# A change to a kernel

A Trainium2 kernel in raw Bass. Each change is traced through the code before it is run; then its result is given, and at the end why.

## The inputs

From the reference program:

~~~python
kernel_name = 'mk_vit_tower_cls_d4_tok_img1024_r4_e944b1'
~~~

The reference program's inputs, by name, type and shape:

~~~text
x: float32 [8, 256, 256, 1]
cls_tok: float32 [1, 1, 256]
L0_tok_Wa: float32 [1024, 1]
L0_tok_ba: float32 [1]
L0_tok_Wd1: float32 [3072, 3]
L0_tok_bd1: float32 [3]
L0_tok_Wd2: float32 [12288, 3]
L0_tok_bd2: float32 [3]
L0_tok_Wd3: float32 [49152, 3]
L0_tok_bd3: float32 [3]
L0_attn_Wk: float32 [64, 256]
L0_attn_Wv: float32 [64, 256]
L0_attn_Wq: float32 [64, 256]
L0_attn_Wg: float32 [1, 256]
L0_attn_bg: float32 [1]
L0_attn_Wo: float32 [256, 64]
L0_ffn_norm_scale: float32 [256]
L0_ffn_w_router: float32 [8, 256]
L0_ffn_w_up: float32 [8, 1024, 256]
L0_ffn_w_down: float32 [8, 256, 512]
L1_attn_Wq_down: float32 [256, 1024]
L1_attn_Wk_down: float32 [256, 1024]
L1_attn_Wv_down: float32 [256, 1024]
L1_attn_Wq_up_c: float32 [64, 8]
L1_attn_Wq_up_e: float32 [64, 8]
L1_attn_Wk_up_c: float32 [64, 8]
L1_attn_Wk_up_e: float32 [64, 8]
L1_attn_Wv_up: float32 [64, 16]
L1_attn_Wc: float32 [256, 256]
L1_ffn_w_router: float32 [16, 256]
L1_ffn_gate_up_proj: float32 [16, 256, 1024]
L1_ffn_down_proj: float32 [16, 512, 256]
L1_ffn_w_gate: float32 [512, 256]
L1_ffn_w_up: float32 [512, 256]
L1_ffn_w_down: float32 [256, 512]
L2_attn_Win_f: float32 [1024, 256]
L2_attn_convw_f: float32 [512, 4]
L2_attn_convb_f: float32 [512]
L2_attn_Wx_f: float32 [80, 512]
L2_attn_Wdt_f: float32 [512, 16]
L2_attn_bdt_f: float32 [512]
L2_attn_Alog_f: float32 [512, 32]
L2_attn_Dp_f: float32 [512]
L2_attn_Wout_f: float32 [256, 512]
L2_attn_ln_g_f: float32 [256]
L2_attn_ln_b_f: float32 [256]
L2_attn_Win_b: float32 [1024, 256]
L2_attn_convw_b: float32 [512, 4]
L2_attn_convb_b: float32 [512]
L2_attn_Wx_b: float32 [80, 512]
L2_attn_Wdt_b: float32 [512, 16]
L2_attn_bdt_b: float32 [512]
L2_attn_Alog_b: float32 [512, 32]
L2_attn_Dp_b: float32 [512]
L2_attn_Wout_b: float32 [256, 512]
L2_attn_ln_g_b: float32 [256]
L2_attn_ln_b_b: float32 [256]
L2_attn_Wfuse: float32 [256, 512]
L2_attn_bfuse: float32 [256]
L2_ffn_gate_w: float32 [8, 256]
L2_ffn_down_w: float32 [8, 64, 256]
L2_ffn_down_b: float32 [8, 64]
L2_ffn_up_w: float32 [8, 256, 64]
L2_ffn_up_b: float32 [8, 256]
L3_attn_W_Q: float32 [256, 256]
L3_attn_W_K: float32 [256, 256]
L3_attn_W_V: float32 [256, 256]
L3_attn_W_K_prime: float32 [256, 256]
L3_attn_W_O: float32 [256, 256]
L3_attn_alpha: float32 []
L3_ffn_router_w: float32 [32, 256]
L3_ffn_router_b: float32 [32]
L3_ffn_weights1: float32 [32, 256, 64]
L3_ffn_bias1: float32 [32, 64]
L3_ffn_weights2: float32 [32, 64, 256]
L3_ffn_bias2: float32 [32, 256]
~~~

## The kernel

This version passes the check below. Parts that the changes do not touch are left out, as marked.

~~~python
from contextlib import ExitStack
import numpy as np
import concourse.bass as bass
from concourse import mybir
F32 = mybir.dt.float32
BF16 = mybir.dt.bfloat16
U32 = mybir.dt.uint32
ALU = mybir.AluOpType
ACT = mybir.ActivationFunctionType
AX = mybir.AxisListType.X
P = 128
B = 8
D = 256
# ... lines 14 to 26 left out
class Link:
    def __init__(self, eng, sem):
        self.eng, self.sem, self.i, self.per, self.k, self.done = eng, sem, None, 0, 0, 0
    def __call__(self, ins):
        ins.then_inc(self.sem, 1)
        self.k += 1
        at = self.done + self.k
        self.eng.wait_ge(self.sem, at if self.i is None else self.i * self.per + at)
    def enter(self, i, per):
        self.done, self.k, self.i, self.per = self.done + self.k, 0, i, per
    def leave(self, rounds):
        assert self.k == self.per, (self.k, self.per)
        self.done, self.k, self.i = self.done + rounds * self.per, 0, None
# ... lines 40 to 55 left out
def section_constants(nc, k, cls_tok):
    with nc.Block() as block:
# ... lines 58 to 62 left out
        def _(dve):
# ... lines 64 to 68 left out
            nc.vector.memset(k.ident[:], 0.0).then_inc(k.const_set, 1)
        @block.gpsimd
        def _(pool):
            pool.wait_ge(k.const_set, 1)
            nc.gpsimd.affine_select(out=k.ident[:], in_=k.ident[:], compare_op=ALU.not_equal, fill=1.0,
                                    base=0, pattern=[[-1, P]], channel_multiplier=1).then_inc(k.const_set, 1)
            pool.wait_ge(k.const_set, 2)
def section_tokens(nc, k, img, wa, wd, tok_b):
# ... lines 77 to 79 left out
    G = 32
    open_section(nc, k, "tokens")
    with ExitStack() as ctx:
        sb = lambda name, shape: ctx.enter_context(nc.sbuf_tensor("tok_" + name, shape, F32))
# ... lines 84 to 95 left out
        ex = sb("ex", [P, 20])
# ... lines 97 to 102 left out
        sigs = img_in, w_in, dots, summed, logits, exped, rec_done, out_done, tok_in = tuple(
            signal(nc, k.sems, "tok_" + n) for n in ("img_in", "w_in", "dots", "summed", "logits", "exped", "rec_done", "out_done", "tok_in"))
        with nc.Block() as block:
            @block.sync
            def _(sp):
                sp.dma_start(pix[:], img).then_inc(img_in, 16)
                for g in range(4):
                    for l in (1, 2, 3):
                        sp.dma_start(w[l][G * g:G * g + G], wd[l]).then_inc(w_in, 16)
                    sp.dma_start(wca[G * g:G * g + G], wa).then_inc(w_in, 16)
                sp.dma_start(bias[:], tok_b.partition_broadcast(P)).then_inc(w_in, 16)
# ... lines 114 to 125 left out
            def _(act):
                act.wait_ge(logits, 1)
                nc.scalar.activation(ex[:], lg[:], ACT.Exp).then_inc(exped, 1)
            @block.vector
            def _(dve):
# ... lines 131 to 156 left out
                dve.wait_ge(w_in, 16 * 17)
                for j, l in enumerate((3, 2, 1)):
                    n = 3 * cols[l] * rows[l]
                    for bb in range(BB):
                        for s in range(3):
                            at = j * 6 + bb * 3 + s
# ... lines 163 to 172 left out
                nc.vector.tensor_tensor(lg[:, 0:18].rearrange("p (l b s) -> p l b s", b=BB, s=3),
                                        sums[:, 0:18].rearrange("p (l b s) -> p l b s", b=BB, s=3),
                                        bias[:, 0:9].rearrange("p (l s) -> p l s", s=3).unsqueeze(2).broadcast_to([P, 3, BB, 3]),
# ... lines 176 to 178 left out
                ex3 = ex[:, 0:18].rearrange("p (g s) -> p g s", s=3)
                link(nc.vector.tensor_reduce(mx[:], lg3, AX, ALU.max))
                nc.vector.tensor_tensor(lg3, lg3, mx[:].unsqueeze(2).broadcast_to([P, 6, 3]), ALU.subtract).then_inc(logits, 1)
                dve.wait_ge(exped, 1)
                nc.vector.tensor_scalar(ex[:, 18:20], ex[:, 18:20], 1.0, None, ALU.add)
                link(nc.vector.tensor_reduce(den[:], ex3, AX, ALU.add))
                nc.vector.reciprocal(ex[:, 18:20], ex[:, 18:20])
                link(nc.vector.reciprocal(den[:], den[:]))
                link(nc.vector.tensor_tensor(ex3, ex3, den[:].unsqueeze(2).broadcast_to([P, 6, 3]), ALU.mult))
                link(nc.vector.tensor_scalar_mul(ex[:], ex[:], 0.5))
                for bb in range(BB):
                    nc.vector.tensor_scalar_mul(low[3][:, bb], low[3][:, bb], ex[:, 18 + bb:19 + bb])
                    for j, l in enumerate((3, 2, 1)):
                        for s in range(3):
                            at = j * 6 + bb * 3 + s
                            last = nc.vector.tensor_scalar_mul(det[l][:, bb, s], det[l][:, bb, s], ex[:, at:at + 1])
# ... lines 195 to 216 left out
def layer_norm(nc, k, block, first=0):
    sq, rstd, ps = [k.ln_sq, k.ln_cen], k.ln_rstd, k.ln_ps
    def tensor(pe, use=None):
# ... lines 220 to 233 left out
        for i in range(first, B):
# ... lines 235 to 237 left out
            if use and i >= 2:
                use(i - 2)
        if use:
            use(B - 2)
            use(B - 1)
# ... lines 243 to 261 left out
    def vector(dve, use=None):
        def center(i):
            dve.wait_ge(k.ln_mean, i - first + 1)
            nc.vector.tensor_tensor(k.x[:, :, i, :], k.h[:, :, i, :], ps[:, 0, 0:T].unsqueeze(1).broadcast_to([P, C, T]), ALU.subtract).then_inc(k.ln_cent, 1)
        def normalize(i):
            dve.wait_ge(k.ln_std, i - first + 1)
            nc.vector.tensor_tensor(k.x[:, :, i, :], k.x[:, :, i, :], rstd[:].unsqueeze(1).broadcast_to([P, C, T]), ALU.mult).then_inc(k.ln_free, 1)
        dve.sem_inc(k.ln_free, 1 + first)
        center(first)
        for i in range(first, B):
# ... lines 272 to 274 left out
            if use:
                dve.wait_ge(k.ln_free, i + 2)
                use(i)
    return tensor, scalar, vector
def section_memory(nc, k, wqv, wk, wg, bg, wo):
# ... lines 280 to 284 left out
    with ExitStack() as ctx:
        sb = lambda name, shape: ctx.enter_context(nc.sbuf_tensor("mem_" + name, shape, F32))
# ... lines 287 to 299 left out
        names = ("w_in w_ready z_done exp_gate gate_one log_gate cum_set turned ccol_set qv_done qv_out keys_done keys_out spread cols decays masked "
                 "scored weighed readed reads_out out_done outed").split()
        s = {n: signal(nc, k.sems, "mem_" + n) for n in names}
        ln_tensor, ln_scalar, ln_vector = layer_norm(nc, k, None)
        with nc.Block() as block:
            @block.sync
            def _(sp):
                for dst, src in ((w_g[:], wg), (nbg[:], bg.partition_broadcast(P)), (w_qv[:], wqv), (w_k[:], wk), (w_o[:], wo)):
                    sp.dma_start(dst, src).then_inc(s["w_in"], 16)
                clear_stale(sp, k)
            @block.gpsimd
            def _(pool):
                for i in range(B):
                    pool.wait_ge(s["decays"], i + 1)
                    for t in range(2):
                        part = dec[:, i % 2, t * T:t * T + P]
                        ins = nc.gpsimd.affine_select(out=part, in_=part, compare_op=ALU.is_ge, fill=0.0, base=0,
                                                      pattern=[[1, P]], channel_multiplier=-1)
                    ins.then_inc(s["masked"], 1)
            @block.tensor
            def _(pe):
# ... lines 321 to 341 left out
                def spread(i):
                    if i == 0:
                        pe.wait_ge(s["cum_set"], 1)
                        pe.wait_ge(k.ln_free, B + 1)
                        for t in range(2):
                            ins = nc.tensor.transpose(p_o[:, 0, t * B:t * B + B], cum[:, t * P:t * P + P], k.ident[0:B, 0:B])
# ... lines 348 to 377 left out
                pe.wait_ge(s["w_in"], 16 * 5)
# ... lines 379 to 428 left out
            def _(dve):
# ... lines 430 to 446 left out
                link(nc.vector.tensor_copy(pick[:], k.ident[0:B, 0:B].unsqueeze(2).broadcast_to([B, B, P])))
                dve.wait_ge(s["w_in"], 16 * 5)
                nc.vector.tensor_copy(w_gd[:, :, 0:B * B:B + 1], w_g[:].unsqueeze(2).broadcast_to([P, C, B]))
# ... lines 450 to 467 left out
        close_section(k, s.values())
HEADS, DH, G, J4 = 16, 16, 4, 4
U = B * G
RING, NB, NE = 3, 6, 4
def attention_slots(A, fold):
    n = {}
    def use(*key):
        n[key] = len(n)
    if fold:
        for m in range(3):
            for c in range(C):
                use("fold", m, c)
    for u in range(-2, U + 2):
        i, g = u // G, u % G
        for a in range(A):
            for jp in range(2):
                if 0 <= u + 1 < U:
                    use("s1", u + 1, a, jp)
                if 0 <= u < U:
                    use("s2", u, a, 1 - jp)
                if a == 0 and jp == 0 and u + 2 < U:
                    use("q", u + 2)
                    use("k", u + 2)
                    if (u + 2) % G == 0:
# ... lines 492 to 498 stand in the diff
        if 0 <= u < U and g == 3:
            use("lt", i)
        if u >= G and g == 0:
            use("lo", i - 1)
        if u >= G and g == 1:
            use("le", i - 1)
            use("w", i - 1)
        if 0 <= u + 1 < U:
# ... lines 507 to 512 stand in the diff
    QS = 2 if rope else 1
    MR = 24 if rope else 16
    SW = 384 if causal else 512
    open_section(nc, k, tag)
    with ExitStack() as ctx:
        sb = lambda name, shape, dt=F32: ctx.enter_context(nc.sbuf_tensor(tag + "_" + name, shape, dt))
        ps = lambda name, shape: ctx.enter_context(nc.psum_tensor(tag + "_" + name, shape, F32))
        wq, wk = sb("wq", [P, QS, C, G * P]), sb("wk", [P, A, C, G * P])
        wv, wo = sb("wv", [P, C, D]), sb("wo", [P, G, D])
        q, kk = sb("q", [P, NB, T]), sb("k", [P, NB, A, T])
        va, vr = sb("va", [P, 2, 2, HEADS, 32]), sb("vr", [HEADS, 2, D])
        vlb = sb("vlb", [HEADS, 2, G, J4, 32])
        xl = sb("xl", [P, 2, C, HEADS])
        qb, kb = sb("qb", [P, 2, G, HEADS]), sb("kb", [P, 2, A, G, HEADS])
        mxr = sb("mxr", [P, A, J4, 2])
        mp = sb("mp", [P, 2, 2, J4, 32])
        ex = sb("ex", [P, NE, 2, SW])
        pl = sb("pl", [HEADS, 2, A, 256])
        os_, rc = sb("os", [P, 2, A, 256]), sb("rc", [P, 2, A, 256])
# ... lines 532 to 538 stand in the diff
        mlq, nlq, slq = sb("mlq", [HEADS, A]), sb("nlq", [HEADS, 2, A]), sb("slq", [HEADS, A])
        plq, pn = sb("plq", [HEADS, A, T]), sb("pn", [HEADS, T])
        pt_, lm = sb("pt", [P, 3, HEADS]), sb("lm", [HEADS, G, J4, 32])
# ... lines 542 to 548 stand in the diff
        order = attention_slots(A, fold)
        def done(eng, *key):
            eng.wait_ge(s["done"], order[key] + 1)
        def read_out(eng, *key):
            eng.wait_ge(free[order[key] % RING], order[key] // RING + 1)
        def bank(*key):
            return ring[:, order[key] % RING]
        def released(ins, *key):
# ... lines 557 to 562 left out
        eye16 = k.ident[0:HEADS, 0:HEADS]
        with nc.Block() as block:
            @block.sync
            def _(sp):
                ld = lambda dst, src: sp.dma_start(dst, src).then_inc(s["w_in"], 16)
# ... lines 568 to 579 left out
                ld(maskf[:], con["mask"])
# ... lines 581 to 587 left out
            def _(pool):
                def last_token(i):
                    pool.wait_ge(k.ln_free, i + 2)
                    if i >= 2:
                        read_out(pool, "v", i - 2)
                    nc.gpsimd.tensor_copy(xl[:, i % 2], k.x[:, :, i, T - 1:T].broadcast_to([P, C, HEADS])).then_inc(s["xl_in"], 1)
                def last_value(i):
                    read_out(pool, "v", i)
                    if i >= 2:
                        pool.wait_ge(s["av_done"], (i - 1) * G * A)
                    nc.gpsimd.tensor_tensor(vlb[:, i % 2, :, :, 0:DH], vr[:, i % 2].rearrange("p (g j d) -> p g j d", j=J4, d=DH),
                                            eye16.rearrange("p (g j) -> p g j", j=J4).unsqueeze(3).broadcast_to([HEADS, G, J4, DH]), ALU.mult).then_inc(s["vl_in"], 1)
                def last_columns(u):
                    i, g = u // G, u % G
                    if i >= 2:
                        read_out(pool, "lq", i - 2)
                        if A == 2:
                            read_out(pool, "lk", u - 2 * G)
                    read_out(pool, "q", u)
                    read_out(pool, "k", u)
                    hs = slice(J4 * g, J4 * g + J4)
                    ins = nc.gpsimd.tensor_tensor(qb[:, i % 2, g, hs], bm[:], q[:, u % NB, T - 1:T].broadcast_to([P, J4]), ALU.mult)
                    if A == 2:
# ... lines 611 to 616 stand in the diff
                    i, g = u // G, u % G
                    if g == 0:
                        if i + 1 < B:
                            last_token(i + 1)
# ... lines 621 to 626 stand in the diff
                def take(*key):
                    n = order[key]
                    assert n == taken[0], (key, n, taken[0])
                    taken[0] += 1
                    if n >= RING:
                        pe.wait_ge(free[n % RING], n // RING)
                    return ring[:, n % RING]
                def given(ins):
                    ins.then_inc(s["done"], 1)
                ln_tensor(pe)
                pe.wait_ge(s["w_in"], 16 * n_in)
                pe.wait_ge(k.ln_free, B + 1)
                if fold:
                    for m, (at, wide) in enumerate(((0, 64), (64, 32), (96, DH))):
                        for c in range(C):
                            dst = take("fold", m, c)
                            for h in range(HEADS):
                                per = BANK // wide
                                ins = nc.tensor.matmul(dst[:, h // per, h % per * wide:h % per * wide + wide], fd[:, m, h, c * P:c * P + P], fu[:, at:at + wide], start=True, stop=True)
                            given(ins)
                    for m in range(3):
                        for c in range(C):
                            read_out(pe, "fold", m, c)
                pe.wait_ge(s["built"], 1)
                def project(u):
# ... lines 652 to 663 left out
                    if g == 0:
# ... lines 665 to 668 left out
                        pe.wait_ge(s["xl_in"], i + 1)
                        for c in range(C):
                            ins = nc.tensor.matmul(dst[0:HEADS, 1, 0:D], xl[:, i % 2, c, :], wv[:, c, :], start=(c == 0), stop=(c == C - 1))
                        given(ins)
                def scores(u, a, jp):
                    row, col = 0 <= u + 1 < U, 0 <= u < U
                    if row:
                        read_out(pe, "q", u + 1)
                        read_out(pe, "k", u + 1)
                        dst1 = take("s1", u + 1, a, jp)
                    if col:
# ... lines 680 to 704 stand in the diff
                        given(ins2)
                def last_key_columns(u):
                    i, g = u // G, u % G
                    dst = take("lc", u)
                    pe.wait_ge(s["kb_in"], u + 1)
                    for a in range(A):
                        for t in range(2):
                            n = (a * 2 + t) * J4
                            ins = nc.tensor.matmul(dst[:, 0, n:n + J4], q[:, u % NB, t * P:t * P + P], kb[:, i % 2, a, g, J4 * g:J4 * g + J4], start=True, stop=True)
                    given(ins)
                def maxima(u):
                    dst = take("m", u)
                    pe.wait_ge(s["mp_in"], u + 1)
                    for t in range(2):
                        ins = nc.tensor.matmul(dst[:, 0, t * P:t * P + P], mp[:, u % 2, t].rearrange("p j w -> p (j w)"), cst[:, NEGI, :], start=True, stop=True)
                    given(ins)
                def last_key_rows(u):
                    i, g = u // G, u % G
                    dst = take("lk", u)
                    read_out(pe, "m", u)
# ... lines 725 to 727 left out
                def values(u, a):
                    i, g = u // G, u % G
                    ua = u * A + a
                    if ua >= 2:
                        pe.wait_ge(s["os_in"], ua - 1)
                    dst = po[:, ua % 2]
                    if A == 2:
                        read_out(pe, "lk", u)
# ... lines 736 to 750 stand in the diff
                    dst = take("d", u)
                    pe.wait_ge(s["os_in"], (u + 1) * A)
                    for a in range(A):
                        ins = nc.tensor.matmul(dst[:, 0, a * 256:a * 256 + 256], cst[:, SEL, :], os_[:, u % 2, a, :], start=True, stop=True)
                    given(ins)
                def last_query(i):
                    dst = take("lq", i)
                    pe.wait_ge(s["kb_in"], (i + 1) * G)
                    for a in range(A):
                        for g in range(G):
                            ins = nc.tensor.matmul(dst[0:HEADS, a, 0:T], qb[:, i % 2, g, :], kk[:, (i * G + g) % NB, a, :], start=(g == 0), stop=(g == G - 1))
                    given(ins)
                def last_turn(i):
                    dst = take("lt", i)
                    pe.wait_ge(s["pn_in"], i + 1)
# ... lines 766 to 769 left out
                def last_out(i):
                    dst = take("lo", i)
                    read_out(pe, "lt", i)
                    for t in range(2):
                        nc.tensor.matmul(dst[0:HEADS, 0, 0:D], pt_[:, t, :], va[:, i % 2, t, :, 0:DH], start=(t == 0), stop=False)
                    given(nc.tensor.matmul(dst[0:HEADS, 0, 0:D], pt_[0:1, 2, :], vr[0:1, i % 2, :], start=False, stop=True))
                def last_spread(i):
                    dst = take("le", i)
                    read_out(pe, "lo", i)
# ... lines 779 to 781 left out
                def outward(i):
                    dst = take("w", i)
                    read_out(pe, "le", i)
                    pe.wait_ge(s["og_in"], (i + 1) * G)
# ... lines 786 to 789 left out
                for u in range(-2, U + 2):
                    i, g = u // G, u % G
                    for a in range(A):
                        scores(u, a, 0)
                        if a == 0 and u + 2 < U:
                            project(u + 2)
                        if a and 0 <= u < U:
                            values(u, a - 1)
# ... lines 798 to 804 stand in the diff
                    if 0 <= u < U and g == 3:
                        last_turn(i)
                    if u >= G and g == 0:
                        last_out(i - 1)
                    if u >= G and g == 1:
                        last_spread(i - 1)
# ... lines 811 to 820 stand in the diff
                ln_scalar(act)
                act.wait_ge(s["built"], 1)
                def take_projections(u):
                    i, g = u // G, u % G
                    if A == 2:
                        done(act, "q", u)
                        released(nc.scalar.copy(q[:, u % NB, :], bank("q", u)[:, 0, 0:T]), "q", u)
                        done(act, "k", u)
                        for a in range(A):
                            ins = nc.scalar.activation(kk[:, u % NB, a, :], bank("k", u)[:, a, 0:T], ACT.Identity, bias=ind[:, a:a + 1])
                        released(ins, "k", u)
                    if g == 0:
                        done(act, "v", i)
                        if A == 2 and i >= 2:
                            act.wait_ge(s["vl_in"], i - 1)
                        if i >= 2:
                            read_out(act, "lo", i - 2)
                        nc.scalar.copy(va[:, i % 2, :, :, 0:DH], bank("v", i)[:, 0, :].rearrange("p (t h d) -> p t h d", t=2, d=DH))
                        released(nc.scalar.copy(vr[:, i % 2, :], bank("v", i)[0:HEADS, 1, 0:D]), "v", i)
                def weigh(u, a, jp):
                    ua = u * A + a
                    done(act, "s2", u, a, jp)
                    if ua >= 2:
                        act.wait_ge(s["av_done"], ua - 1)
                    released(nc.scalar.activation(ex[:, (ua * 2 + 1 - jp) % NE], bank("s2", u, a, jp)[:, :, 0:SW], ACT.Exp, scale=scale), "s2", u, a, jp)
                def take_values(u, a):
                    ua = u * A + a
                    act.wait_ge(s["av_done"], ua + 1)
                    if u >= 2:
                        act.wait_ge(s["og_in"], u - 1)
                    nc.scalar.copy(os_[:, u % 2, a, :], po[:, ua % 2, 0:256]).then_inc(s["os_in"], 1)
                def invert(u):
                    done(act, "d", u)
                    if u >= 2:
                        act.wait_ge(s["og_in"], u - 1)
                    r = rc[:, u % 2].rearrange("p a t -> p (a t)")
                    nc.scalar.activation(r, bank("d", u)[:, 0, 0:A * 256], ACT.Ln).then_inc(s["log_in"], 1)
                    act.wait_ge(s["log_in"], u + 1)
                    released(nc.scalar.activation(r, r, ACT.Exp, scale=-1.0), "d", u)
                def weigh_last_query(i):
                    done(act, "lq", i)
                    act.wait_ge(s["nlq_in"], i + 1)
# ... lines 863 to 865 left out
                def weigh_last_key(u):
                    done(act, "lk", u)
                    if u >= 2:
                        act.wait_ge(s["av_done"], (u - 1) * A)
                    released(nc.scalar.activation(pl[:, u % 2].rearrange("p a t -> p (a t)"), bank("lk", u)[0:HEADS, 0, :], ACT.Exp, scale=scale), "lk", u)
                for u in range(-2, U + 2):
                    i, g = u // G, u % G
                    for a in range(A):
                        if 0 <= u < U:
                            weigh(u, a, 1)
                        if a == 0 and u + 2 < U:
                            take_projections(u + 2)
                        if a and 0 <= u < U:
# ... lines 879 to 889 stand in the diff
            @block.vector
            def _(dve):
                link = Link(dve, k.dve_link)
                for tile in (mp, qb, kb, vlb, lm, bm):
                    ins = nc.vector.memset(tile[:], 0.0)
                link(ins)
                nc.vector.memset(va[:, :, :, :, DH:32], 1.0)
                for j in range(J4):
# ... lines 898 to 908 stand in the diff
                ln_vector(dve)
                if fold:
                    for m in range(3):
                        for c in range(C):
                            done(dve, "fold", m, c)
                            src = bank("fold", m, c)
                            if m == 0:
                                for hh in range(2):
# ... lines 917 to 924 left out
                def take_projections(u):
                    b = u % NB
                    done(dve, "q", u)
                    src = bank("q", u)
                    nc.vector.tensor_tensor(t1[:], src[:, 1, 0:T], rp[:, 1, :], ALU.mult)
                    link(nc.vector.tensor_tensor(q[:, b, :], src[:, 0, 0:T], rp[:, 0, :], ALU.mult))
                    released(nc.vector.tensor_tensor(q[:, b, :], q[:, b, :], t1[:], ALU.add), "q", u)
                    done(dve, "k", u)
                    released(nc.vector.scalar_tensor_tensor(out=kk[:, b, 0, :], in0=bank("k", u)[:, 0, 0:T], scalar=ind[:, 2:3], in1=rp[:, 2, :], op0=ALU.add, op1=ALU.mult), "k", u)
                def row_maxima(u, a, jp):
                    done(dve, "s1", u, a, jp)
                    src = bank("s1", u, a, jp)
                    js = slice(2 * jp, 2 * jp + 2)
# ... lines 938 to 945 stand in the diff
                    if causal and jp:
                        read_out(dve, "s1", u, a, jp)
                        dve.sem_inc(s["mp_in"], 1)
                def with_last_key(u):
                    done(dve, "lc", u)
                    read_out(dve, "s1", u, A - 1, 1)
                    if u >= 2:
                        read_out(dve, "m", u - 2)
                    for a in range(A):
                        ins = nc.vector.tensor_tensor(mp[:, u % 2, :, :, MR + a], mxr[:, a].rearrange("p j t -> p t j"),
                                                      bank("lc", u)[:, 0, a * 2 * J4:(a + 1) * 2 * J4].rearrange("p (t j) -> p t j", t=2), ALU.max)
                    released(ins, "lc", u)
                    read_out(dve, "lc", u)
                    dve.sem_inc(s["mp_in"], 1)
                def lower_query(u):
                    done(dve, "m", u)
                    released(nc.vector.tensor_tensor(q[:, u % NB, 0:256], q[:, u % NB, 0:256], bank("m", u)[:, 0, 0:256], ALU.add), "m", u)
                def scale_values(u):
                    i, g = u // G, u % G
                    read_out(dve, "d", u)
                    o, r = os_[:, u % 2], rc[:, u % 2]
                    dst = og[:, i % 2, g, 0:256]
                    if A == 1:
                        nc.vector.tensor_tensor(dst, o[:, 0, :], r[:, 0, :], ALU.mult).then_inc(s["og_in"], 1)
                    else:
                        if u:
                            dve.wait_ge(s["og_in"], u)
                        nc.vector.scalar_tensor_tensor(out=t1[:, 0:256], in0=o[:, 0, :], scalar=al[:, 0:1], in1=r[:, 0, :], op0=ALU.mult, op1=ALU.mult)
                        link(nc.vector.scalar_tensor_tensor(out=dst, in0=o[:, 1, :], scalar=al[:, 1:2], in1=r[:, 1, :], op0=ALU.mult, op1=ALU.mult))
                        nc.vector.tensor_tensor(dst, dst, t1[:, 0:256], ALU.add).then_inc(s["og_in"], 1)
                def last_query_max(i):
                    done(dve, "lq", i)
                    link(nc.vector.tensor_reduce(mlq[:], bank("lq", i)[0:HEADS, 0:A, 0:T], AX, ALU.max))
                    nc.vector.tensor_scalar(nlq[:, i % 2, :], mlq[:], -scale, None, ALU.mult).then_inc(s["nlq_in"], 1)
                def last_query_norm(i):
                    read_out(dve, "lq", i)
                    link(nc.vector.tensor_reduce(slq[:], plq[:], AX, ALU.add))
                    link(nc.vector.reciprocal(slq[:], slq[:]))
                    if A == 1:
                        nc.vector.tensor_scalar(pn[:], plq[:, 0, :], slq[:, 0:1], None, ALU.mult).then_inc(s["pn_in"], 1)
                    else:
                        link(nc.vector.tensor_tensor(slq[:], slq[:], al[0:HEADS, :], ALU.mult))
                        link(nc.vector.tensor_scalar(pn[:], plq[:, 0, :], slq[:, 0:1], None, ALU.mult))
                        nc.vector.scalar_tensor_tensor(out=pn[:], in0=plq[:, 1, :], scalar=slq[:, 1:2], in1=pn[:], op0=ALU.mult, op1=ALU.add).then_inc(s["pn_in"], 1)
                def take_turned(i):
                    done(dve, "lt", i)
# ... lines 992 to 994 left out
                def take_last_out(i):
                    done(dve, "lo", i)
                    released(nc.vector.tensor_tensor(lm[:, :, :, 0:DH], bank("lo", i)[0:HEADS, 0, 0:D].rearrange("p (g j d) -> p g j d", j=J4, d=DH),
                                                     eye16.rearrange("p (g j) -> p g j", j=J4).unsqueeze(3).broadcast_to([HEADS, G, J4, DH]), ALU.mult), "lo", i)
                def take_last_spread(i):
                    done(dve, "le", i)
                    released(nc.vector.tensor_copy(og[:, i % 2, :, T - 1], bank("le", i)[:, 0, 0:G]), "le", i)
                def add(i):
                    done(dve, "w", i)
                    released(nc.vector.tensor_tensor(k.h[:, :, i, :], k.h[:, :, i, :], bank("w", i)[:, :, 0:T], ALU.add), "w", i)
                for u in range(-2, U + 2):
                    i, g = u // G, u % G
                    for a in range(A):
                        for jp in range(2):
                            if 0 <= u + 1 < U:
                                row_maxima(u + 1, a, jp)
                            if a == 0 and jp == 0 and rope and u + 2 < U:
                                take_projections(u + 2)
                    if A == 2 and 0 <= u + 1 < U:
# ... lines 1014 to 1020 stand in the diff
                    if 0 <= u < U and g == 3:
                        take_turned(i)
                    if u >= G and g == 0:
                        take_last_out(i - 1)
                    if u >= G and g == 1:
                        take_last_spread(i - 1)
# ... lines 1027 to 1032 stand in the diff
NQ_ = 8
QN = NS_ // NQ_
TU = T + KC - 1
def section_mamba(nc, k, con, dirs, bfuse, normed=0):
    UN = 2 * B
    L = T - 1
    open_section(nc, k, "mamba")
    with ExitStack() as ctx:
        sb = lambda name, shape, dt=F32: ctx.enter_context(nc.sbuf_tensor("ssm_" + name, shape, dt))
        ps = lambda name, shape: ctx.enter_context(nc.psum_tensor("ssm_" + name, shape, F32))
        w_in, w_x = sb("win", [P, C, 2 * DI]), sb("wx", [P, DJ, 2 * NS_ + RK])
# ... lines 1044 to 1055 left out
        eyeb = sb("eyeb", [3 * NS_, NS_], BF16)
# ... lines 1057 to 1065 left out
        py = ps("py", [P, 2, BANK])
        pm = k.ln_ps
        names = ("w_first w_in w_ready eye_set rates in_back out_back x_in proj_done proj_free lead uc_done xd_done xd_out part_set part_cut stacked last_bc last_out rate_l decay_l sum_l y_last z_last dt_done "
                 "dt_free dt_exp dt_set c_done c_free b_done b_free da_done b_set hc_done y_free ys_done o_done o_out "
                 "sqd var std scaled normed f_done f_out conv_link soft_link soft_low soft_top last_link act_head act_tail").split()
# ... lines 1071 to 1076 left out
        def one_state(n):
            return eyeb[:, n:n + 1].broadcast_to([3 * NS_, P])
# ... lines 1079 to 1091 left out
            def link(ins):
                n[0] += 1
                assert n[0] <= per
                ins.then_inc(sem, 1)
                eng.wait_ge(sem, u * per + n[0])
            return link
        with nc.Block() as block:
            @block.sync
            def _(sp):
                f, b = dirs
                first = ((w_in[:], f["win"]), (cols[:, 0], f["cols"]), (w_x[:], f["wx"]), (w_dt[2 * NS_:], f["wdt"]), (a_n[:, 0], f["alog"]),
                         (a_n[:, 1], b["alog"]), (cols[:, 1], b["cols"]), (w_out[:, 0], f["wout"]), (w_out[:, 1], b["wout"]), (w_fu[:], f["wfu"]), (lnc[:, 0, 0:2], f["ln"]),
                         (lnc[:, 1, 0:2], b["ln"]), (lnc[:, 0, 2], bfuse), (eye3[:], con["sel"]))
                for n, (dst, src) in enumerate(first):
                    sp.dma_start(dst, src).then_inc(s["w_first" if n < 2 else "w_in"], 16)
# ... lines 1107 to 1110 left out
                for dst, src in ((w_in[:], b["win"]), (w_x[:], b["wx"]), (w_dt[2 * NS_:], b["wdt"])):
# ... lines 1112 to 1115 left out
            def _(pool):
# ... lines 1117 to 1131 left out
                def cut(u, m):
                    pool.wait_ge(s["part_set"], 2 * u + m + 1)
                    r = slice(0, 2 * NS_)
                    nc.gpsimd.tensor_tensor(rank[r, :], rank[r, :], part[:, m, :], ALU.subtract).then_inc(s["part_cut"], 1)
                def cut_low(u, v, lo, hi, at):
                    w, js = hi - lo, slice(lo, hi)
                    link = soft_link(u, at)
                    if lo == 0:
                        pool.wait_ge(s["dt_exp"], u + 1)
                    link(nc.gpsimd.tensor_tensor(e1[:, js], e1[:, js], dtu2[:, v, js], ALU.mult), w)
                    nc.gpsimd.tensor_tensor(e1[:, js], e1[:, js], e2[:, js], ALU.subtract).then_inc(s["soft_low"], w)
                def soften(u, v, lo, hi, at):
                    w, js = hi - lo, slice(lo, hi)
                    link = soft_link(u, at)
                    pool.wait_ge(s["soft_top"], Turn(u, DJ)(hi))
                    settle(pool, k)
                    link(nc.gpsimd.tensor_tensor(e1[:, js], e1[:, js], e2[:, js], ALU.add), w)
                    link(nc.gpsimd.tensor_tensor(dt2[:, v, js], dt2[:, v, js], e1[:, js], ALU.add), w)
                    nc.gpsimd.tensor_tensor(dtu2[:, v, js], dt2[:, v, js], uc2[:, v, js], ALU.mult).then_inc(s["dt_set"], w)
                def soft_link(u, at):
                    n = [at]
                    def link(ins, w):
                        n[0] += w
                        ins.then_inc(s["soft_link"], w)
                        pool.wait_ge(s["soft_link"], u * 3 * DJ + n[0])
                    return link
                def last_rate(u, v, d):
                    nc.gpsimd.tensor_tensor(da_l[:], a_n[:, d], dt2[:, v, :, L:T].broadcast_to([P, DJ, NS_]), ALU.mult).then_inc(s["rate_l"], 1)
                def last_token(u, v, d):
                    link = per_unit(pool, s["last_link"], u, 4)
                    nc.gpsimd.tensor_tensor(y_l[:, 1, :], uc2[:, v, :, L], cols[:, d, :, KC + 2], ALU.mult)
                    over_j = lambda ap: ap.unsqueeze(1).broadcast_to([P, DJ, NS_])
                    link(nc.gpsimd.tensor_tensor(t_l[:], dtu2[:, v, :, L:T].broadcast_to([P, DJ, NS_]), over_j(bc_l[:, v, 0]), ALU.mult))
# ... lines 1165 to 1176 left out
                def body(u, v, d, before, after):
                    scanned, summed, c_free = Turn(u, SUB, 4), Turn(u, NCH, 2), Turn(u, NS_, 2)
                    for n in range(NCH):
# ... lines 1180 to 1199 left out
                        if after is not None:
# ... lines 1201 to 1208 left out
                            if n in (9, 10):
                                cut(u + 1, n - 9)
# ... lines 1211 to 1218 left out
                for m in range(2):
                    cut(0, m)
# ... lines 1221 to 1229 left out
            def _(pe):
                ln_tensor(pe)
                pe.wait_ge(s["w_first"], 16 * 2)
                def project(u, n):
                    pe.wait_ge(s["proj_free"], Turn(u, 8, 2)(n - 1))
                    for c in range(C):
                        ins = nc.tensor.matmul(pm[:, n % 2, 0:T], w_in[:, c, n * P:n * P + P], k.xb[:, c, 0:T], start=(c == 0), stop=(c == C - 1))
# ... lines 1237 to 1253 left out
                def spread_last(u, v):
                    pe.wait_ge(s["stacked"], u + 1)
                    for m, src in enumerate((bst2, cst2)):
                        ins = nc.tensor.matmul(pm[:, 0, m * NS_:m * NS_ + NS_], src[:, v, L:T].broadcast_to([3 * NS_, P]), eyeb[:], start=True, stop=True)
# ... lines 1258 to 1264 left out
                def total(u, v, d, n, m):
# ... lines 1266 to 1272 left out
                    for o in range(2):
                        st = 2 * m + o
                        ins = nc.tensor.matmul(py[:, j % 2, 0:L], k.ident[:], hc[:, n % 2, st, :], start=False, stop=(q == QN - 1 and st == NQ_ - 1))
# ... lines 1276 to 1362 left out
                pe.wait_ge(s["w_in"], 16 * 12)
# ... lines 1364 to 1383 left out
            def _(act):
# ... lines 1385 to 1411 left out
                def stack(u, v):
                    act.wait_ge(s["part_cut"], 2 * u + 2)
                    for m, src in enumerate((part[:, 0], part[:, 1], rank)):
                        at = slice(m * NS_, m * NS_ + NS_)
# ... lines 1416 to 1520 left out
                act.wait_ge(s["w_in"], 16 * 12)
# ... lines 1522 to 1540 left out
            def _(dve):
# ... lines 1542 to 1546 left out
                dve.wait_ge(s["w_in"], 16 * 12)
                nc.vector.tensor_scalar_min(a_n[:], a_n[:], 83.0).then_inc(s["rates"], 1)
                nc.vector.tensor_copy(eyeb[:], eye3[:]).then_inc(s["eye_set"], 1)
                link(nc.vector.tensor_reduce(w_mid[:], w_out[:], AX, ALU.add))
                link(nc.vector.tensor_scalar_mul(w_mid[:], w_mid[:], 1.0 / D))
                nc.vector.tensor_tensor(w_out[:], w_out[:], w_mid[:].unsqueeze(3).broadcast_to([P, 2, DJ, D]), ALU.subtract).then_inc(s["w_ready"], 1)
# ... lines 1553 to 1563 left out
                def out_last(u):
                    dve.wait_ge(s["sum_l"], u + 1)
                    nc.vector.tensor_reduce(y_l[:, 0, :], t_l[:], AX, ALU.add).then_inc(s["y_last"], 1)
                def scale(u):
                    dve.wait_ge(s["std"], u + 1)
                    nc.vector.tensor_tensor(k.ln_cen[:], k.ln_cen[:], pm[:, 1, 0:T].unsqueeze(1).broadcast_to([P, C, T]), ALU.mult).then_inc(s["scaled"], 1)
# ... lines 1570 to 1578 left out
                def product(u, v, p):
# ... lines 1580 to 1582 left out
                    b2 = pb[:, p % 4]
                    dve.wait_ge(s["b_done"], Turn(u, SUB)(p + 1))
                    nc.vector.tensor_tensor(b2, b2, dtu2[:, v, j:j + 1, 0:L].broadcast_to([P, 2, L]), ALU.mult).then_inc(s["b_set"], 1)
# ... lines 1586 to 1620 left out
def section_adapters(nc, k, w_g, w_d, b_d, w_u, b_u):
    E, BN = 8, 64
    HC = E * BN // P
    open_section(nc, k, "adapters")
    with ExitStack() as ctx:
        sb = lambda name, shape, dt=F32: ctx.enter_context(nc.sbuf_tensor("ada_" + name, shape, dt))
# ... lines 1627 to 1631 left out
        lg, ex, wt = sb("lg", [B, E]), sb("ex", [B, E]), sb("wt", [B, E])
# ... lines 1633 to 1635 left out
        diag = sb("diag", [B, B, E])
# ... lines 1637 to 1641 left out
        py = k.ln_ps
        s = {n: signal(nc, k.sems, "ada_" + n) for n in "w_in pooled logits sm_in sm_out diag_set spread gates_set h_done h_act h_scaled y_done y_out".split()}
        ln_tensor, ln_scalar, ln_vector = layer_norm(nc, k, None)
        with nc.Block() as block:
            @block.sync
            def _(sp):
                for dst, src in ((wg[:], w_g), (wd[:], w_d), (wu[:], w_u), (bd[:], b_d), (bu[:], b_u), (iota[:], k.iota[0:E].partition_broadcast(P))):
                    sp.dma_start(dst, src).then_inc(s["w_in"], 16)
                clear_stale(sp, k)
            @block.tensor
            def _(pe):
# ... lines 1653 to 1669 left out
                pe.wait_ge(s["w_in"], 16 * 6)
# ... lines 1671 to 1677 left out
                nc.tensor.matmul(pl[:, 0:B * E], k.ones[0:B, 0:P], diag[:].rearrange("p b e -> p (b e)"), start=True, stop=True).then_inc(s["spread"], 1)
# ... lines 1679 to 1684 left out
            def _(act):
                ln_scalar(act)
                act.wait_ge(s["sm_in"], 1)
                nc.scalar.activation(ex[:], lg[:], ACT.Exp).then_inc(s["sm_out"], 1)
                act.wait_ge(s["w_in"], 16 * 6)
# ... lines 1690 to 1699 left out
            def _(dve):
# ... lines 1701 to 1720 left out
                dve.wait_ge(s["w_in"], 16 * 6)
# ... lines 1722 to 1736 left out
                nc.vector.tensor_tensor(diag[:], wt[:].unsqueeze(1).broadcast_to([B, B, E]), k.ident[0:B, 0:B].unsqueeze(2).broadcast_to([B, B, E]), ALU.mult).then_inc(s["diag_set"], 1)
# ... lines 1738 to 1761 left out
def section_sparse(nc, k, tag, E, top, w_router, w_up, w_down, b_router=None, scale=None, shared=False, ahead=0):
# ... lines 1763 to 1765 left out
    NBLK = (K * NTOK + E * (P - 1)) // P
# ... lines 1767 to 1774 left out
    with ExitStack() as ctx:
        sb = lambda name, shape, dt=F32: ctx.enter_context(nc.sbuf_tensor(tag + "_" + name, shape, dt))
# ... lines 1777 to 1786 left out
        inv, row = sb("inv", [P, 3, NBLK]), sb("row", [P, 2, NBLK])
# ... lines 1788 to 1847 left out
        with nc.Block() as block:
# ... lines 1849 to 1913 left out
            def _(pe):
# ... lines 1915 to 1927 left out
                def turn_and_route(i):
                    if i == 0:
                        pe.wait_ge(s["rw_set"], 1)
                    for m in chunks_of[i]:
                        w = chunk_width(m)
                        at = slice(m * P, m * P + w)
# ... lines 1934 to 1982 left out
                def invert():
                    pe.wait_ge(s["onehot"], 1)
                    for n in range(NR):
                        ins = nc.tensor.matmul(slots_ps(), at_row[:, n, :], at_blk[:, n], start=(n == 0), stop=(n == NR - 1))
                    ins.then_inc(s["inverted"], 1)
# ... lines 1988 to 2163 left out
            def _(dve):
# ... lines 2165 to 2175 left out
                def center(i):
                    dve.wait_ge(s["mean"], i + 1)
                    nc.vector.tensor_tensor(k.x[:, :, i % B, :], k.h[:, :, i % B, :], pu[:, i % 2, 0, 0:T].unsqueeze(1).broadcast_to([P, C, T]), ALU.subtract).then_inc(s["cent"], 1)
# ... lines 2179 to 2288 left out
                def take_rows_of_slots():
# ... lines 2290 to 2295 left out
                    nc.vector.tensor_copy(row_x[:], row[:, K - 1, :]).then_inc(s["row_x_set"], 1)
# ... lines 2297 to 2299 left out
                    nc.vector.tensor_copy(row_y[:], row[:, 0, :]).then_inc(s["row_y_set"], 1)
# ... lines 2301 to 2347 left out
        close_section(k, [*s.values(), *wsem, *gsem])
def build(nc, a, out, last):
    with ExitStack() as ctx:
        sb = lambda name, shape, dt=F32: ctx.enter_context(nc.sbuf_tensor(name, shape, dt))
# ... lines 2352 to 2360 left out
        k.ident = sb("ident", [P, P])
# ... lines 2362 to 2400 left out
def kmajors(w):
    E, K, M = w.shape
# ... lines 2403 to 2511 left out
~~~

## The check

Each version is built for the chip and then run in the instruction-level simulator with its race detector on. The run must end, and the outputs must be finite and agree with the reference within bounds. A version can fail by a data race, a semaphore race, a deadlock, NaN or inf, wrong values, a read of memory that it has not written, or a refusal by the build. The simulator fills memory that was never written with NaN and refuses most reads of bytes that still belong to an earlier tile.

## Change 1, to the kernel above

~~~diff
--- before.py
+++ after.py
@@ -492,7 +492,7 @@
                         use("v", (u + 2) // G)
         if A == 2 and 0 <= u + 1 < U:
             use("lc", u + 1)
-        if 1 <= u <= U:
+        if A == 2 and 1 <= u <= U:
             use("d", u - 1)
         if 0 <= u < U and g == 2:
             use("lq", i)
@@ -507,6 +507,8 @@
             use("m", u + 1)
             if A == 2:
                 use("lk", u + 1)
+        if A == 1 and 1 <= u <= U:
+            use("d", u - 1)
     return n
 def section_attention(nc, k, tag, causal, scale, con, w_q, w_k, w_v, w_o, fold=None, rope=None, w_k2=None, alpha=None, normed=0):
     A = 2 if w_k2 is not None else 1
@@ -532,7 +534,7 @@
         og, t1 = sb("og", [P, 2, G, T]), sb("t1", [P, T])
         cst = sb("cst", [P, 2, P])
         maskf = sb("maskf", [P, 2, P])
-        maskb, eyeb = sb("maskb", [P, 2, 3 * P], BF16), sb("eyeb", [P, P], BF16)
+        causal_add = sb("cadd", [P, 2, P]) if causal else None
         ind, bm = sb("ind", [P, 3]), sb("bm", [P, J4])
         al = sb("al", [P, 2])
         rp = sb("rp", [P, 3, T]) if rope else None
@@ -542,7 +544,7 @@
         ring = ps("ring", [P, RING, 2, BANK])
         po = k.ln_ps
         NEGI, SEL = 0, 1
-        names = "w_in done built xl_in vl_in kb_in mp_in log_in av_done os_in og_in nlq_in pn_in".split()
+        names = "w_in done built xl_in vl_in kb_in mp_in log_in av_done os_in og_in nlq_in pn_in cut_in".split()
         s = {n: signal(nc, k.sems, tag + "_" + n) for n in names}
         free = [signal(nc, k.sems, tag + "_free%d" % n) for n in range(RING)]
         ln_tensor, ln_scalar, ln_vector = layer_norm(nc, k, None, normed)
@@ -611,6 +613,11 @@
                         for a in range(A):
                             ins = nc.gpsimd.tensor_tensor(kb[:, i % 2, a, g, hs], bm[:], kk[:, u % NB, a, T - 1:T].broadcast_to([P, J4]), ALU.mult)
                     ins.then_inc(s["kb_in"], 1)
+                def cut(u):
+                    for jp in (1, 0):
+                        read_out(pool, "s2", u, 0, jp)
+                        diag = ex[:, (u * A + 1 - jp) % NE, :, 0:2 * P].rearrange("p o (r q) -> p o r q", r=2)
+                        nc.gpsimd.affine_select(out=diag, in_=diag, pattern=[[0, 2], [0, 2], [1, P]], compare_op=ALU.is_ge, fill=0.0, base=0, channel_multiplier=-1).then_inc(s["cut_in"], 1)
                 pool.wait_ge(s["built"], 1)
                 last_token(0)
                 for u in range(U):
@@ -621,6 +628,10 @@
                         if A == 2:
                             last_value(i)
                     last_columns(u)
+                    if causal and u:
+                        cut(u - 1)
+                if causal:
+                    cut(U - 1)
             @block.tensor
             def _(pe):
                 taken = [0]
@@ -680,25 +691,19 @@
                         read_out(pe, "m", u)
                         dst2 = take("s2", u, a, 1 - jp)
                     b1, b2 = (u + 1) % NB, u % NB
-                    if causal:
-                        for o in range(2):
-                            if row:
-                                nc.tensor.matmul(dst1[:, o, 0:SW], eyeb[:], maskb[:, 0, :], start=True, stop=False)
-                            if col:
-                                nc.tensor.matmul(dst2[:, o, 0:SW], eyeb[:], maskb[:, 1, :], start=True, stop=False)
                     for t in range(2):
                         for o in range(2):
                             if row:
                                 j = 2 * jp + o
                                 r = slice(32 * j, 32 * j + 32)
-                                at, w = (t * P, (t + 1) * P) if causal else (t * 256, 256)
-                                ins1 = nc.tensor.matmul(dst1[:, o, at:at + w], q[r, b1, t * P:t * P + P], kk[r, b1, a, 0:w], start=not causal, stop=not causal or t == 1)
+                                at, w = (256 * (1 - t), (t + 1) * P) if causal else (t * 256, 256)
+                                ins1 = nc.tensor.matmul(dst1[:, o, at:at + w], q[r, b1, t * P:t * P + P], kk[r, b1, a, 0:w], start=True, stop=True)
                         for o in range(2):
                             if col:
                                 j = 2 * (1 - jp) + o
                                 r = slice(32 * j, 32 * j + 32)
-                                at, q0 = (t * 256, t * P) if causal else (t * 256, 0)
-                                ins2 = nc.tensor.matmul(dst2[:, o, at:at + 256 - q0], kk[r, b2, a, t * P:t * P + P], q[r, b2, q0:256], start=not causal, stop=not causal or t == 1)
+                                at, q0 = (P * (1 - t), t * P) if causal else (t * 256, 0)
+                                ins2 = nc.tensor.matmul(dst2[:, o, at:at + 256 - q0], kk[r, b2, a, t * P:t * P + P], q[r, b2, q0:256], start=True, stop=True)
                     if row:
                         given(ins1)
                     if col:
@@ -736,15 +741,18 @@
                         pe.wait_ge(s["vl_in"], i + 1)
                         nc.tensor.matmul(dst[:, 0:256], vlb[:, i % 2, g].rearrange("p j w -> p (j w)"), pl[:, u % 2, a, :], start=True, stop=False)
                     read_out(pe, "v", i)
-                    read_out(pe, "s2", u, a, 1)
-                    read_out(pe, "s2", u, a, 0)
+                    if causal:
+                        pe.wait_ge(s["cut_in"], 2 * u + 2)
+                    else:
+                        read_out(pe, "s2", u, a, 1)
+                        read_out(pe, "s2", u, a, 0)
                     for t in range(2):
                         for jp in (1, 0):
                             e = (ua * 2 + 1 - jp) % NE
                             for o in range(2):
                                 j = 2 * jp + o
-                                q0 = t * P if causal else 0
-                                ins = nc.tensor.matmul(dst[32 * j:32 * j + 32, q0:256], va[:, i % 2, t, g * J4 + j, :], ex[:, e, o, t * 256:t * 256 + 256 - q0],
+                                at, q0 = (P * (1 - t), t * P) if causal else (t * 256, 0)
+                                ins = nc.tensor.matmul(dst[32 * j:32 * j + 32, q0:256], va[:, i % 2, t, g * J4 + j, :], ex[:, e, o, at:at + 256 - q0],
                                                        start=(A == 1 and t == 0), stop=(t == 1))
                     ins.then_inc(s["av_done"], 1)
                 def denominators(u):
@@ -798,7 +806,9 @@
                         scores(u, a, 1)
                     if A == 2 and 0 <= u + 1 < U:
                         last_key_columns(u + 1)
-                    if 1 <= u <= U:
+                    if A == 1 and 1 <= u <= U:
+                        values(u - 1, 0)
+                    if A == 2 and 1 <= u <= U:
                         denominators(u - 1)
                     if 0 <= u < U and g == 2:
                         last_query(i)
@@ -811,10 +821,12 @@
                         outward(i - 1)
                     if 0 <= u + 1 < U:
                         maxima(u + 1)
-                    if 0 <= u < U:
+                    if A == 2 and 0 <= u < U:
                         values(u, A - 1)
                     if A == 2 and 0 <= u + 1 < U:
                         last_key_rows(u + 1)
+                    if A == 1 and 1 <= u <= U:
+                        denominators(u - 1)
                 assert taken[0] == len(order)
             @block.scalar
             def _(act):
@@ -879,11 +891,15 @@
                             take_values(u, a - 1)
                         if 0 <= u < U:
                             weigh(u, a, 0)
-                    if 1 <= u <= U:
+                    if A == 1 and 1 <= u <= U:
+                        take_values(u - 1, 0)
+                    if A == 2 and 1 <= u <= U:
                         invert(u - 1)
                     if 0 <= u < U and g == 2:
                         weigh_last_query(i)
-                    if 0 <= u < U:
+                    if A == 1 and 1 <= u <= U:
+                        invert(u - 1)
+                    if A == 2 and 0 <= u < U:
                         take_values(u, A - 1)
                     if A == 2 and 0 <= u + 1 < U:
                         weigh_last_key(u + 1)
@@ -898,11 +914,10 @@
                     nc.vector.memset(bm[32 * j:32 * j + 32, j:j + 1], 1.0)
                 for v in range(2):
                     nc.vector.tensor_copy(vlb[:, v, :, :, DH:32], eye16.rearrange("p (g j) -> p g j", j=J4).unsqueeze(3).broadcast_to([HEADS, G, J4, 32 - DH]))
-                ins = nc.vector.tensor_copy(eyeb[:], k.ident[:])
                 dve.wait_ge(s["w_in"], 16 * n_in)
-                nc.vector.tensor_copy(maskb[:, :, 0:P], maskf[:])
-                nc.vector.memset(maskb[:, :, P:2 * P], 0.0)
-                ins = nc.vector.tensor_copy(maskb[:, :, 2 * P:3 * P], maskf[:])
+                if causal:
+                    for r in range(2):
+                        ins = nc.vector.tensor_copy(causal_add[:, r, :], maskf[:, 0, :])
                 if alpha is not None:
                     ins = nc.vector.tensor_scalar(al[:, 1:2], al[:, 0:1], -1.0, 1.0, ALU.mult, ALU.add)
                 ins.then_inc(s["built"], 1)
@@ -938,8 +953,9 @@
                     if causal:
                         if u >= 2:
                             read_out(dve, "m", u - 2)
-                        nc.vector.tensor_reduce(mp[:, u % 2, 0, js, MR], src[:, :, 0:P], AX, ALU.max)
-                        ins = nc.vector.tensor_reduce(mp[:, u % 2, 1, js, MR], src[:, :, P:3 * P], AX, ALU.max)
+                        link(nc.vector.tensor_tensor(src[:, :, P:3 * P], src[:, :, P:3 * P], causal_add[:].rearrange("p r s -> p (r s)").unsqueeze(1).broadcast_to([P, 2, 2 * P]), ALU.add))
+                        nc.vector.tensor_reduce(mp[:, u % 2, 1, js, MR], src[:, :, 0:2 * P], AX, ALU.max)
+                        ins = nc.vector.tensor_reduce(mp[:, u % 2, 0, js, MR], src[:, :, 2 * P:3 * P], AX, ALU.max)
                     else:
                         ins = nc.vector.tensor_reduce(mxr[:, a, js, :], src.rearrange("p o (t s) -> p o t s", t=2), AX, ALU.max)
                     released(ins, "s1", u, a, jp)
@@ -1014,7 +1030,7 @@
                         with_last_key(u + 1)
                     if 0 <= u < U and g == 3:
                         last_query_norm(i)
-                    if 1 <= u <= U:
+                    if A == 2 and 1 <= u <= U:
                         scale_values(u - 1)
                     if 0 <= u < U and g == 2:
                         last_query_max(i)
@@ -1027,6 +1043,8 @@
                         add(i - 1)
                     if 0 <= u + 1 < U:
                         lower_query(u + 1)
+                    if A == 1 and 1 <= u <= U:
+                        scale_values(u - 1)
         close_section(k, [*s.values(), *free])
 DI, NS_, RK, KC = 512, 32, 16, 4
 DJ = DI // P
~~~

### Trace

1. Hunks in order.
- Slots: `d` stays where it was for A==2; for A==1 it moves after `m`.
- `maskb`/`eyeb` go; `causal_add` [P,2,P] fp32 arrives when causal.
- Semaphore `cut_in` is added.
- Pool gains `cut(u)`, an in-place `affine_select` on `ex`.
- `scores`: the mask matmuls go, columns are laid out anew, every matmul has start and stop set.
- `values`: the causal branch waits on `cut_in`; `ex` is read at `at`.
- PE: for A==1, `values(u-1,0)` follows the scores and `denominators` ends the trip.
- ACT: for A==1, `take_values(u-1,0)`, then `weigh_last_query`, then `invert`.
- DVE setup copies `maskf[:,0]` twice; `row_maxima` adds it in PSUM; `scale_values` goes last for A==1.

2. Which cases run? For A==1, `mp_in` is raised only under `if causal and jp`, and `q` is evacuated only by DVE under `rope`; with A==2 causal, `mp_in` would be raised twice per unit. So A==1 goes with causal and rope, A==2 with neither. A==2 keeps its slot order, its waits and its offsets (`t * 256`, q0=0).

3. Does the s1 layout fit the mask and maxima? t=0: at=256, w=128, columns 256:384. t=1: at=0, w=256, columns 0:256. Diagonal blocks are 128:256 (queries and keys 128..255) and 256:384 (0..127), exactly `src[:, :, P:3 * P]`. The old bias for `dst1` was `maskb[:, 0, :]`, built from `maskf[:,0]` on diagonal blocks, the copy now used. Maxima: t=1 from 0:256, t=0 from 256:384. Correct.

4. And s2? t=0: at=128, 256 wide, 128:384. t=1: at=0, 128 wide, queries 128..255. Diagonals are 0:128 and 128:256, the `0:2 * P` that `cut` views as [P,2,2,128]. The condition is q - p >= 0 with key on the partition: later keys become 0.0. `values` reads t=0 from 128:384 into 0:256 and t=1 from 0:128 into 128:256. All of 0:384 is written before ACT reads `0:SW`.

5. Could unmasked Exp overflow? The causal row maximum has been subtracted by `lower_query`, so a future key may give a positive exponent. Inf needs a scaled excess near 88; layer-normed input makes that remote, though weights are not printed. The select replaces the entry by a constant rather than multiplying it.

6. PSUM flags. Two `start=True` writes share one bank on disjoint columns. The Trainium skill states that first_mm clears bits, not data, and nothing accumulates afterwards. Row tiles 2jp and 2jp+1 go to different banks (`o`), so within one slot no two row tiles share a bank.

7. DVE in-place add: one PSUM input, one SBUF input, fp32 PSUM output; legal. The reads after it are held by `link(...)`. Its `ins` closes with `released`, so PE retakes the slot afterwards. `causal_add` is written by the r=0 copy and the r=1 copy, the latter carrying `built`; PE waits `built`, and DVE reads only after `done("s1")`. The r=0 copy precedes the r=1 copy on a strict-FIFO engine. For A==2 the `alpha` line must supply `ins`; `al` is used for A==2 throughout, so alpha is given.

8. Cut ordering on `ex`. Unit u uses slots (2u)%4 and (2u+1)%4. `cut(u)` waits `read_out` of both s2 keys, each released by the ACT Exp. `values(u)` waits `cut_in >= 2u+2`: u=0 gives 2, u=15 gives 32, u=31 gives 64, and 32 cuts of two raise 64. ACT's `weigh(u)` waits `av_done >= u-1`, hence `values(u-2)`, hence `cut(u-2)`. Pool needs no cross-core wait: each select touches its own partitions. GpSimd touches SBUF only.

9. Slot order against `take`. Slots for A==1: s1, s2, q, k, (v), s1, s2, lq, lt, lo, le, w, m, d. PE: scores, project, scores, `values` (no slot), lq, lt, lo, le, w, `maxima`, `denominators`. The orders agree, so the assertion holds.

10. Deadlock on a plain trip. Indices: s1 0, s2 1, q 2, k 3, s1 4, s2 5, m 6, d 7; next s1 8 needs 5, s2 9 needs 6, q 10 needs 7. Slot 5 is freed by `weigh(u,0,0)`, which needs `values(u-2)` from the trip before. Slot 6 is freed by `lower_query(u+1)`, which DVE reaches before `scale_values`. Slot 7 is freed by `invert(u-1)`. `denominators(u-1)` waits `os_in >= u`, from `take_values(u-1)`, which needs only `values(u-1)`, already issued. No cycle.

11. Trip g==2 (u=4i+2): `last_query` waits `kb_in >= 4i+4`, from Pool's `last_columns(4i+3)`. Pool must first pass `cut(4i+1)`, whose Exp belongs to trip 4i+1. ACT then waits lq and `nlq_in`; DVE reaches `last_query_max` before `lower_query` and `scale_values`. Closed. `project(4i)` in trip 4i-2 needs `last_token(i)` from Pool trip 4i-4, ahead of that trip's cut.

12. Buffer reuse under the later `values`. va for item i+1 is written in trip 4i+2 after `read_out(act, "lo", i - 1)`; PE issued `values(4i-1)` in trip 4i before `last_out(i-1)`, and matmuls complete in order. `po` alternates and waits `os_in >= ua-1`. `os_` and `rc` wait `og_in >= u-1`, raised by `scale_values(u-2)`, which follows `read_out("d", u-2)`.

13. Does `outward` get its data? `outward(i-1)` at u=4i+1 wants `og_in >= 4i`; `scale_values(4i-1)` closes DVE trip 4i. Last trips: at u=32, `cut(31)`, `values(31)`, `take_values(31)`, d(31), `invert(31)`, `scale_values(31)`; at u=33, outward(7) with 32.

14. Removed waits: the causal branch loses direct s2 waits, but `cut` carries them. Space falls: 1792 bytes out, at most 1024 in. Uses of `eyeb` or `maskb` in omitted lines cannot be seen, nor can the semaphore pool; one more signal is few beside the mamba list.

15. Weighing: no fault stands. The riskiest access is Pool's in-place write of `ex` between ACT and PE; `pe.wait_ge(s["cut_in"], 2 * u + 2)` closes its reader and `act.wait_ge(s["av_done"], ua - 1)` its next writer. Residual risks are overflow before the cut and operand rules of the four-dimensional select. The version is expected to pass.

Verdict before the run: it passes the check (chance of passing: 84 in 100).

### Result

The version failed with a data race.

~~~text
RaceCondition: Single-core race (core 0)
READ(lat_ex) without proper synchronization with prior op WRITE(lat_ex) which is Pool instruction #117, but this READ is only synchronized with Pool instructions through #112.
Prior Instruction I-4668 :  PL TensorScalarAffineSelect wait:S[lat_free1]>=7 out=[dt.float32@lat_ex_set+768:[[3072, 128], [384, 2], [1, 256]]] in=[R[Pool_zero], dt.float32@lat_ex_set+768:[[3072, 128], [384, 2], [1, 256]]] base=0 pattern=[[0, 2], [0, 2], [1, 128]] channel_multiplier=-1 compare_op=AluOpType.is_ge fill_value=nan  update:S[lat_cut_in]++1
Current Instruction I-4673 :  PL TensorScalarAffineSelect wait:S[lat_free1]>=8 out=[dt.float32@lat_ex_set+768:[[3072, 128], [384, 2], [1, 256]]] in=[R[Pool_zero], dt.float32@lat_ex_set+768:[[3072, 128], [384, 2], [1, 256]]] base=0 pattern=[[0, 2], [0, 2], [1, 128]] channel_multiplier=-1 compare_op=AluOpType.is_ge fill_value=nan  update:S[lat_cut_in]++1
~~~

## Trying a fix

Both operations are `cut` selects on `lat_ex` at offset 768. A buffer of `ex` is 2 * 384 = 768 elements, so both touch buffer 1. With six fold slots, as `fold` gives for C = 2, `s2` of unit 0, jp=0 has order 19 (`lat_free1` >= 7), and unit 1, jp=1 has order 22 (>= 8). The new `(u * A + 1 - jp) % NE` gives 1 for both, whereas `weigh` and `values` use `ua * 2 + 1 - jp`: 1 and 2. Unit 1 thus recuts unit 0's buffer without waiting for Pool #117, being synchronized only through #112, and leaves its own buffer uncut. Step 8 assumed the correct numbering. The repair must supply the missing factor of two; a wait would only order writes to the wrong buffer. No other printed index of `ex` has this slip.

~~~diff
--- before.py
+++ after.py
@@ -617,5 +617,5 @@
                     for jp in (1, 0):
                         read_out(pool, "s2", u, 0, jp)
-                        diag = ex[:, (u * A + 1 - jp) % NE, :, 0:2 * P].rearrange("p o (r q) -> p o r q", r=2)
+                        diag = ex[:, (u * A * 2 + 1 - jp) % NE, :, 0:2 * P].rearrange("p o (r q) -> p o r q", r=2)
                         nc.gpsimd.affine_select(out=diag, in_=diag, pattern=[[0, 2], [0, 2], [1, P]], compare_op=ALU.is_ge, fill=0.0, base=0, channel_multiplier=-1).then_inc(s["cut_in"], 1)
                 pool.wait_ge(s["built"], 1)
~~~

Unit u now cuts the two buffers that its own Exp filled and its `values` reads. A buffer returns after two units, and the chain `cut_in`, `values`, `av_done`, `weigh`, `free` orders the next cut behind the earlier one. No instruction, wait or byte is added. What remains is a fault that the early stop hid: a slot deadlock later in the section, or an overflow before the cut. Neither appears in the printed order, so a pass is likely. Chance of passing: 88 in 100.

The patched version passed the check.

The pass confirms that the index was the fault. The patch cures it, adds no wait and gives up nothing; the patched version was not run on a chip. "leaves its own buffer uncut" is inexact: unit 1's jp=0 select takes buffer 2, so buffer 3 is the one left uncut in time. That this call has `fold` and C = 2 rests on left-out lines, though the wait values fit. The pass shows no overflow fault on these inputs.

## Why change 1 failed

An in-place pass must name the buffer that its writer filled and its reader will read, because semaphores order counts of events, not addresses. Before the change nothing wrote `ex` between ACT and PE: the mask entered PSUM ahead of Exp, and the `s2` waits sufficed.

A chip would be harmed, by the code alone. Buffer 3 of unit 1 can reach `values(1)` with future keys uncut: `cut(2)` names it next, and `values(1)` does not wait for that cut.

The trace in hindsight. Step 8 went wrong. It says "Unit u uses slots (2u)%4 and (2u+1)%4", which is the index of `weigh` and `values`, and gave `cut` the same slots without evaluating its own expression. Step 2 had already established A==1 for the causal case, so the difference was computable.

The same step's "Pool needs no cross-core wait: each select touches its own partitions" is right about the cores. It did not settle the order that the check demands of two Pool instructions on the same bytes. In the patched version a slot returns only two units later, and the chain through `cut_in`, `av_done` and the `s2` release supplies that order.

Step 4 compared the columns of `cut` with those of `scores` but not the slot dimension of the same expression. Step 15 named the right buffer and closed it with semaphores that protect `ex` only if all three users name the same slot. The counts of step 8 (2, 32, 64) are correct; they count cuts, not where the cuts land.

Two smaller slips did not decide the case. Step 2 says that with A==2 and causal `mp_in` would be raised twice per unit; `row_maxima` would raise it twice and `with_last_key` once more. Step 10 says that `take_values(u-1)` "needs only `values(u-1)`"; from unit 2 on it also waits for `og_in`, which `scale_values(u-3)` raises two trips earlier, so that wait closes no cycle.

To carry over. When a change inserts an in-place pass between a writer and a reader of a rotating buffer, evaluate the slot expression of all three for at least units 0 and 1 with the actual constants; matching semaphore counts do not show that the slots match.
